# A change to a kernel

A Trainium2 kernel in raw Bass. Each change is traced through the code before it is run; then its result is given, and at the end why.

## The inputs

From the reference program:

~~~python
kernel_name = 'mk_seq_postln_d1_jaxref_r8_4ea00f'
~~~

The reference program's inputs, by name, type and shape:

~~~text
L0_attn_resid: float32 [16, 256, 256]
L0_attn_norm_w: float32 [256]
L0_attn_W_skip: float32 [512, 256]
L0_attn_W_in: float32 [512, 256]
L0_attn_conv_w: float32 [512, 1, 4]
L0_attn_conv_b: float32 [512]
L0_attn_W_d1: float32 [128, 512]
L0_attn_W_d2: float32 [512, 128]
L0_attn_b_d2: float32 [512]
L0_attn_W_Bm: float32 [16, 512]
L0_attn_W_Cm: float32 [16, 512]
L0_attn_A_log: float32 [512, 16]
L0_attn_W_D: float32 [512]
L0_attn_W_out: float32 [256, 512]
L0_ffn_gate_w: float32 [8, 256]
L0_ffn_w_gate: float32 [8, 256, 176]
L0_ffn_w_up: float32 [8, 256, 176]
L0_ffn_w_down: float32 [8, 176, 256]
L0_ffn_shgate_w: float32 [256]
L0_ffn_shw_gate: float32 [256, 352]
L0_ffn_shw_up: float32 [256, 352]
L0_ffn_shw_down: float32 [352, 256]
~~~

## The kernel

This version passes the check below. Parts that the changes do not touch are left out, as marked.

~~~python
from contextlib import ExitStack
import concourse.bass as bass
from concourse import mybir
ALU = mybir.AluOpType
ACT = mybir.ActivationFunctionType
AX = mybir.AxisListType
F32 = mybir.dt.float32
F32R = mybir.dt.float32r
P = 128
EPS = 1e-5
class Group:
    def __init__(self, base, it=None):
        self.base, self.it = base, it
    def __add__(self, d):
        return Group(self.base + d, self.it)
    def count(self, per, k):
        fixed = self.base * per + k
        return fixed if self.it is None else self.it * (2 * per) + fixed
    def held(self, eng, per, k):
        if self.it is None:
            return self.count(per, k)
        reg = eng.alloc_register()
        eng.reg_mov(reg, self.count(per, k))
        return eng.snap(reg)
    def beyond(self, n):
        return self.base >= n
    def index(self):
        return self.base if self.it is None else self.it * 2 + self.base
def build(nc, resid, w_xin, norm_w, conv_w, conv_b, w_d1, w_d2, b_d2, w_bc, a_log, w_dd, w_out,
          w_router, w_gate, w_up, w_down, tri, ident, out):
    NG, L, D = resid.shape
    TT = L // P
    KD = D // P
    E = w_dd.shape[0] * w_dd.shape[1]
    J = E // P
    NS = a_log.shape[2]
    R = w_d2.shape[0]
    TAPS = conv_w.shape[2]
    NX = w_router.shape[2] - 1
    NXS = NX + 1
    FEAT = w_gate.shape[2]
    CH = FEAT // 5
    HX = CH // 2
    STEPS = TT * FEAT // CH
    FT = (FEAT + P - 1) // P
    LAST = FEAT - (FT - 1) * P
    PIECES = ((0, 1, 2, 3), (4, 5, 6, 7), (8, 9, 10), (11, 12, 13))
    NP = TT * len(PIECES)
    QUAD = 4
    NQ = NS // QUAD
    SLOTS = J * NQ
    PAIRS = 2 * SLOTS
    DRING = 2
    TRING = 4
    PR = 8
    LAG = 3
    PJ = NS // 2
    LONG = 1e20
    assert TT == 2 and KD == 2 and J == 4 and FT == 14 and TAPS == 4 and R == P and NX == 8 and CH * 5 == FEAT
    def on_vector(k):
        return k % 4 == 3
    def vector_units(k):
        return sum(on_vector(m) for m in range(k + 1))
    def pool_units(k):
        return k + 1 - vector_units(k)
    VU, PU = vector_units(PAIRS - 1), pool_units(PAIRS - 1)
    def last_step(n):
        t, pieces = n // len(PIECES), PIECES[n % len(PIECES)]
        return t * (STEPS // TT) + (min((pieces[-1] + 1) * P, FEAT) - 1) // CH
    def covering(i):
        t, end = i // (STEPS // TT), (i % (STEPS // TT) + 1) * CH
        return t * len(PIECES) + next(n for n, p in enumerate(PIECES) if min((p[-1] + 1) * P, FEAT) >= end)
    def turned(i):
        return next((n for n in range(NP) if last_step(n) == i), None)
    with ExitStack() as ctx:
        def sb(name, shape, dt=F32):
            return ctx.enter_context(nc.sbuf_tensor(name, shape, dt))
        def ps(name, shape, dt=F32):
            return ctx.enter_context(nc.psum_tensor(name, shape, dt))
        def sem(name):
            return ctx.enter_context(nc.semaphore(name))
# ... lines 82 to 85 left out
        wd1 = sb("wd1", [P, J, R])
        wd2 = sb("wd2", [R, E])
        bd2 = sb("bd2", [P, J])
        wbc = sb("wbc", [P, J, 2 * NS])
        amat = sb("amat", [P, J, NS])
        wdd = sb("wdd", [P, J])
        wout = sb("wout", [P, J, D])
        wrt = sb("wrt", [P, KD, NXS])
        wgh = sb("wgh", [P, KD, FEAT], F32R)
        wgl = sb("wgl", [P, KD, FEAT], F32R)
        wuh = sb("wuh", [P, KD, FEAT], F32R)
        wul = sb("wul", [P, KD, FEAT], F32R)
        wdn = sb("wdn", [P, FT, D])
        lower = sb("lower", [P, NX, NX])
# ... lines 100 to 120 left out
        dbx = sb("dbx", [P, DRING, QUAD, L])
        pr = sb("pr", [P, PR, 2, L])
# ... lines 123 to 135 left out
        hid = sb("hid", [P, FEAT])
        hT = sb("hT", [P, TRING, 4, P])
        ob = sb("ob", [P, TT, D])
        bcd = nc.dram_tensor("bc_scratch", [2, 2 * NS, L], F32, kind="Internal").ap()
# ... lines 140 to 145 left out
        def part(a, *shape):
            n = 1
            for m in shape:
                n *= m
            v = ups[:, a:a + n]
            if len(shape) == 2:
                v = v.rearrange("p (a b) -> p a b", a=shape[0])
            if len(shape) == 3:
                v = v.rearrange("p (a b c) -> p a b c", a=shape[0], b=shape[1])
            return v
        lg = part(0, TT, NXS)
        sgt = part(32, TT, 1)
        ex = part(64, TT, NX)
        top = part(96, TT, NX)
        eq = part(128, TT, NX, NX)
        mv2 = ops[:, 0, 0:2 * TT].rearrange("p (t m) -> p t m", t=TT)
        w0_in = sem("w0_in")
        w_in = sem("w_in")
        wgu_in = sem("wgu_in")
        wf_in = sem("wf_in")
        prep_act = sem("prep_act")
        prep = sem("prep")
        prep_wout = sem("prep_wout")
        PREP = 5
        xr_in = sem("xr_in")
        res_in = sem("res_in")
        bc_st = sem("bc_st")
        b_in = [sem(f"b_in{q}") for q in range(NQ)]
        c_in = [sem(f"c_in{q}") for q in range(NQ)]
        out_st = sem("out_st")
        squares = sem("squares")
# ... lines 177 to 217 left out
        x1T_low = sem("x1T_low")
        wgu_part = sem("wgu_part")
        lg_ps = sem("lg_ps")
        rt1 = sem("rt1")
# ... lines 222 to 225 left out
        g_tanh = sem("g_tanh")
        g_read = sem("g_read")
        u_ps = sem("u_ps")
        h_done = sem("h_done")
        hT_ps = sem("hT_ps")
        hT_read = sem("hT_read")
        dn_ps = sem("dn_ps")
        z2_done = sem("z2_done")
        ln2_stat = sem("ln2_stat")
        ln2_root = sem("ln2_root")
        ln2_inv = sem("ln2_inv")
        out_done = sem("out_done")
        block = ctx.enter_context(nc.Block())
        USES = [
            ("skip0", 1, "S", 0, sk_done, 2, 1),
            ("skip1", 0, "S", 0, sk_done, 2, 2),
            ("xnT", 1, "P", 1, xnT_done, 2, 2),
            ("in0", 1, "P", 1, xa_done, 2, 1),
            ("yb3", 0, "F", -1, yg_done, J, 4),
            ("outp", 0, "F", -1, ln1_inv, 2, 2),
            ("x1T", 0, "F", -1, x1T_low, 1, 1),
            ("in1", 0, "P", 1, xa_done, 2, 2),
            ("yb0", 1, "S", 0, yg_done, J, 1),
            ("d1", 0, "P", 1, d1_read, 2, 2),
            ("d2_0", 0, "P", 1, d2_read, 8, 4),
# ... lines 251 to 256 left out
        PLACE = {u[0]: i for i, u in enumerate(USES)}
        def bank(name):
            return work[USES[PLACE[name]][1]]
        def halves(name):
            return bank(name)[:].rearrange("p (h t) -> p h t", h=2)
        def stages(g):
            if g.it is not None:
                return "RPSFT"
            n = g.base
            return "".join(c for c, m in (("R", n + 2), ("P", n + 1), ("S", n), ("F", n - 1), ("T", n - 2))
                           if 0 <= m < NG)
        def last_reader(name, g):
            i, body = PLACE[name], g
            while True:
                i -= 1
                if i < 0:
                    i, body = len(USES) - 1, body + -1
                    if body.it is None and body.base < -2:
                        return None
                _, b, stage, off, s, per, k = USES[i]
                if b == USES[PLACE[name]][1] and stage in stages(body):
                    return s, (body + off).count(per, k)
        def run(eng, body):
            for n in (-2, -1, 0, 1, 2):
                body(Group(n), n % 2)
            with eng.Fori(0, (NG - 6) // 2) as it:
                body(Group(3, it), 1)
                body(Group(4, it), 0)
            for n in range(NG - 3, NG + 2):
                body(Group(n), n % 2)
        @block.sync
        def _(sp):
            def load_weights():
                for dst, src in ((wd1, w_d1), (wbc, w_bc), (wd2, w_d2), (bd2, b_d2), (amat, a_log),
                                 (wdd, w_dd), (wout, w_out)):
                    sp.dma_start(dst[:], src).then_inc(w_in, 16)
                for dst, src in ((wrt, w_router), (lower, tri)):
                    sp.dma_start(dst[:], src).then_inc(wf_in, 16)
                sp.dma_start(wdn[:, 0:FT - 1, :], w_down[0:(FT - 1) * P, :].rearrange("(f p) d -> p f d", p=P))\
                    .then_inc(wf_in, 16)
                sp.dma_start(wdn[0:LAST, FT - 1, :], w_down[(FT - 1) * P:FEAT, :]).then_inc(wf_in, 16)
            def load_gates(a, b):
                for n in range(a, b):
                    if n:
                        sp.wait_ge(wgu_part, 2 * n)
                    sp.dma_start(hid[:], (w_gate, w_up)[n // KD][:, n % KD, :]).then_inc(wgu_in, 16)
            tokens = resid.rearrange("g (t p) d -> p (g t) d", p=P)
            result = out.rearrange("g (t p) d -> p (g t) d", p=P)
            def body(g, par):
                has, q, r, e = stages(g), g + 1, g + 2, g + -2
                rows_r = tokens[:, bass.ds(sp.snap(r.index() * TT), TT), :] if "R" in has else None
                rows_g = tokens[:, bass.ds(sp.snap(g.index() * TT), TT), :] if "S" in has else None
                rows_e = result[:, bass.ds(sp.snap(e.index() * TT), TT), :] if "T" in has else None
                if g.it is None and g.base == 0:
                    load_gates(0, KD)
                if "R" in has:
                    if "P" in has:
                        sp.wait_ge(xnT_ps, q.count(1, 1))
                    sp.dma_start(xr[:], rows_r).then_inc(xr_in, 16)
                if g.it is None and g.base == -2:
                    load_weights()
                if "S" in has:
                    if "T" in has:
                        sp.wait_ge(z2_done, e.count(1, 1))
                    sp.dma_start(x1[:, par], rows_g).then_inc(res_in, 16)
                if g.it is None and g.base == 0:
                    load_gates(KD, 2 * KD)
                if "P" in has:
                    stored = q.held(sp, 16, 16)
                    used = [g.held(sp, SLOTS, (J - 1) * NQ + n + 1) for n in range(NQ)]
                    ends = [2 * ((J - 1) * NQ + n) + 1 for n in range(NQ)]
                    pool_used = [g.held(sp, PU, pool_units(k)) for k in ends]
                    dve_used = [g.held(sp, VU, vector_units(k)) for k in ends]
                    sp.wait_ge(d1_read, q.count(2, 2))
                    sp.dma_start(bcd[1 - par], bcs[:]).then_inc(bc_st, 16)
                    sp.wait_ge(bc_st, stored)
                    for n in range(NQ):
                        if "S" in has:
                            sp.wait_ge(dbx_full, used[n])
                        sp.dma_start(Bb[:, n * QUAD:(n + 1) * QUAD, :],
                                     bcd[1 - par, n * QUAD:(n + 1) * QUAD, :].unsqueeze(0)
                                     .broadcast_to([P, QUAD, L])).then_inc(b_in[n], 16)
                        if "S" in has:
                            sp.wait_ge(cmul_dve, dve_used[n])
                            sp.wait_ge(cmul_pool, pool_used[n])
                        sp.dma_start(Cb[:, n * QUAD:(n + 1) * QUAD, :],
                                     bcd[1 - par, NS + n * QUAD:NS + (n + 1) * QUAD, :].unsqueeze(0)
                                     .broadcast_to([P, QUAD, L])).then_inc(c_in[n], 16)
                if "T" in has:
                    sp.wait_ge(out_done, e.count(2, 2))
                    sp.dma_start(rows_e, ob[:]).then_inc(out_st, 16)
# ... lines 348 to 350 left out
        def _(pe):
            mm = nc.tensor.matmul
            def turn(dst, src, start, stop):
                return mm(dst, src, idn[:], start=start, stop=stop, is_transpose=True, skip_group_check=True)
            def take(name, g):
                w = last_reader(name, g)
                if w is not None:
                    pe.wait_ge(w[0], w[1])
            def body(g, par):
                has, q, f, e = stages(g), g + 1, g + -1, g + -2
                qar = 1 - par
                def xnorm_turn():
                    pe.wait_ge(xn_done, q.count(2, 2))
                    take("xnT", g)
                    w = bank("xnT")[:].rearrange("p (k t) -> p k t", k=KD)
                    for k in range(KD):
                        for t in range(TT):
                            last = turn(w[:, k, t * P:(t + 1) * P], xr[:, t, k * P:(k + 1) * P], True, True)
                    last.then_inc(xnT_ps, 1)
                def in_proj(i):
                    if i == 0:
                        pe.wait_ge(xnT_done, q.count(2, 2))
                    take(f"in{i}", g)
                    w = halves(f"in{i}")
                    for h in range(2):
                        j = 2 * i + h
                        for k in range(KD):
                            last = mm(w[:, h, :], wxin[:, k, j * P:(j + 1) * P], xnT[:, k, :],
                                      start=(k == 0), stop=(k == KD - 1))
                    last.then_inc(in_ps, 1)
                def skip(i):
                    take(f"skip{i}", g)
                    w = halves(f"skip{i}")
                    for h in range(2):
                        j = J + 2 * i + h
                        for k in range(KD):
                            last = mm(w[:, h, :], wxin[:, k, j * P:(j + 1) * P], xnT[:, k, :],
                                      start=(k == 0), stop=(k == KD - 1))
                    last.then_inc(skip_ps, 1)
                def d1():
                    if g.it is None and g.base == -1:
                        pe.wait_ge(w_in, 16 * 7)
                    pe.wait_ge(xa_done, q.count(2, 2))
                    take("d1", g)
                    w = bank("d1")
                    for j in range(J):
                        mm(w[:, 0:L], wd1[:, j, :], xa[:, qar, j, :], start=(j == 0), stop=(j == J - 1))
                def bc():
                    w = bank("d1")
                    for j in range(J):
                        last = mm(w[0:2 * NS, L:2 * L], wbc[:, j, :], xa[:, qar, j, :],
                                  start=(j == 0), stop=(j == J - 1))
                    last.then_inc(d1_ps, 1)
                def d2(i):
                    if i == 0:
                        pe.wait_ge(d1_read, q.count(2, 1))
                    take(f"d2_{i}", g)
                    w = halves(f"d2_{i}")
                    for h in range(2):
                        j = 2 * i + h
                        last = mm(w[:, h, :], wd2[:, j * P:(j + 1) * P], r1[:], start=True, stop=True)
                    last.then_inc(d2_ps, 1)
                def y_back(gr, j):
                    pe.wait_ge(yT_copied, gr.count(J, j + 1))
                    take(f"yb{j}", g)
                    w = bank(f"yb{j}")
                    for t in range(TT):
                        last = turn(w[:, t * P:(t + 1) * P], yTs[:, j % 2, t, :], True, True)
                    last.then_inc(yb_ps, 1)
                def out_proj(t):
                    if t == 0:
                        if g.it is None and g.base == 1:
                            pe.wait_ge(wf_in, 16 * 4)
                            pe.wait_ge(wgu_part, 4 * KD)
                            pe.wait_ge(prep_wout, 1)
                        pe.wait_ge(yg_done, f.count(J, J))
                        take("outp", g)
                    w = bank("outp")[:].rearrange("p (t d) -> p t d", t=TT)
                    for j in range(J):
                        last = mm(w[:, t, :], sk[:, qar, j, t * P:(t + 1) * P], wout[:, j, :],
                                  start=(j == 0), stop=(j == J - 1))
                    if t == TT - 1:
                        last.then_inc(outp_ps, 1)
                def x1_turn():
                    pe.wait_ge(x1_done, f.count(2, 2))
                    take("x1T", g)
                    w = bank("x1T")[:].rearrange("p (k t) -> p k t", k=KD)
                    for k in range(KD):
                        for t in range(TT):
                            last = turn(w[:, k, t * P:(t + 1) * P], x1[:, qar, t, k * P:(k + 1) * P], True, True)
                    last.then_inc(x1T_ps, 1)
                def router():
                    pe.wait_ge(x1T_low, f.count(1, 1))
                    if f.beyond(1):
                        pe.wait_ge(hT_read, f.count(NP, 0))
                    for t in range(TT):
                        for k in range(KD):
                            for n, x in enumerate((x1Th, x1Tl)):
                                last = mm(lg[:, t, :], x[:, k, t * P:(t + 1) * P].bitcast(F32), wrt[:, k, :],
                                          start=(k == 0 and n == 0), stop=(k == KD - 1 and n == 1),
                                          skip_group_check=True)
                    last.then_inc(lg_ps, 1)
                def in_parts(dst, i, whi, wlo):
                    t, a = i // (STEPS // TT), i % (STEPS // TT) * CH
                    for k in range(KD):
                        for n, (w, x) in enumerate(((whi, x1Th), (wlo, x1Th), (whi, x1Tl))):
                            last = mm(dst, x[:, k, t * P:(t + 1) * P], w[:, k, a:a + CH],
                                      start=(k == 0 and n == 0), stop=(k == KD - 1 and n == 2),
                                      skip_group_check=True)
                    return last
                def gate(f, i):
                    if i == 0:
                        pe.wait_ge(x1T_low, f.count(1, 1))
                    if i or f.beyond(1):
                        pe.wait_ge(g_read, f.count(STEPS, i))
                    in_parts(gps[:], i, wgh, wgl).then_inc(g_ps, 1)
                def up(f, i):
                    if i == 0:
                        pe.wait_ge(rt2, f.count(RT2, RT2))
                    elif turned(i - 1) is None:
                        pe.wait_ge(h_done, f.count(STEPS, i))
                    else:
                        pe.wait_ge(hT_read, f.count(NP, turned(i - 1) + 1))
                    in_parts(ups[:, 0:CH], i, wuh, wul).then_inc(u_ps, 1)
                def rows_of(p):
                    return P if p < FT - 1 else LAST
                def hid_turn(f, n):
                    pe.wait_ge(h_done, f.count(STEPS, last_step(n) + 1))
                    for m, p in enumerate(PIECES[n % len(PIECES)]):
                        last = turn(ups[0:rows_of(p), m * P:(m + 1) * P], hid[:, p * P:p * P + rows_of(p)], True, True)
                    last.then_inc(hT_ps, 1)
                def down(f, n):
                    t, pieces = n // len(PIECES), PIECES[n % len(PIECES)]
                    pe.wait_ge(hT_read, f.count(NP, n + 1))
                    if n == 0 and f.beyond(1):
                        pe.wait_ge(ln2_inv, f.count(2, 0))
                    for m, p in enumerate(pieces):
                        last = mm(ops[:, t, :], hT[0:rows_of(p), n % TRING, m, :], wdn[0:rows_of(p), p, :],
                                  start=(p == 0), stop=(p == FT - 1), skip_group_check=True)
                    last.then_inc(dn_ps, 1)
                def sum_states(gr, k):
                    j, first, final = k // PJ, k % PJ == 0, k % PJ == PJ - 1
                    if first:
                        if j or gr.beyond(1):
                            pe.wait_ge(yT_copied, gr.count(J, j))
                        pe.wait_ge(xd_done, gr.count(J, j + 1))
                        for t in range(TT):
                            turn(yT[:, j % 2, t, :], xd[:, j % 2, t * P:(t + 1) * P], t == 0, False)
                    if on_vector(k):
                        pe.wait_ge(cmul_dve, gr.count(VU, vector_units(k)))
                    else:
                        pe.wait_ge(cmul_pool, gr.count(PU, pool_units(k)))
                    for n in range(2):
                        for t in range(TT):
# ... lines 505 to 551 left out
                for s in range(2 * SLOTS):
                    for half, stage, do in work_of:
                        if half == s and any(c in has for c in stage):
                            do()
                    if "S" in has and s >= LAG:
                        sum_states(g, s - LAG)
                    if "F" in has and s < LAG:
                        sum_states(f, PAIRS - LAG + s)
            pe.wait_ge(w0_in, 16 * 5)
            run(pe, body)
        @block.scalar
        def _(act):
            af = nc.scalar.activation
            for dst, src in ((wxin, w_xin), (idn, ident), (normw, norm_w), (convw, conv_w), (convb, conv_b)):
                act.dma_start(dst[:], src).then_inc(w0_in, 16)
            act.wait_ge(prep, PREP)
            def body(g, par):
                has, q, r, f, e = stages(g), g + 1, g + 2, g + -1, g + -2
                qar = 1 - par
                def exp_alog():
                    if g.it is None and g.base == -1:
                        act.wait_ge(w_in, 16 * 7)
                        af(amat[:], amat[:], ACT.Exp).then_inc(prep_act, 1)
                def mean_square():
                    act.wait_ge(xr_in, r.count(16, 16))
                    if "P" in has:
                        act.wait_ge(rms_root, r.count(1, 0))
                    for t in range(TT):
                        af(sqd[:], xr[:, t, :], ACT.Square, scale=float(D) ** -0.5,
                           accum_out=msq[:, t:t + 1]).then_inc(squares, 1)
                        act.wait_ge(squares, r.count(2, t + 1))
                def rms_sqrt():
                    af(root[:, 0, :], msq[:], ACT.Sqrt, bias=eps[:]).then_inc(rms_root, 1)
                def normalise():
                    act.wait_ge(rms_inv, r.count(1, 1))
                    for t in range(TT):
                        af(xr[:, t, :], xr[:, t, :], ACT.Copy, scale=inv[:, 0, t:t + 1]).then_inc(xn_done, 1)
                def copy_xnT():
                    act.wait_ge(xnT_ps, q.count(1, 1))
                    if "S" in has:
                        act.wait_ge(skip_ps, g.count(2, 2))
                    w = bank("xnT")[:].rearrange("p (k t) -> p k t", k=KD)
                    for k in range(KD):
                        af(xnT[:, k, :], w[:, k, :], ACT.Copy, scale=normw[:, k:k + 1]).then_inc(xnT_done, 1)
                def conv_first(i):
                    act.wait_ge(in_ps, q.count(2, i + 1))
                    if i == 0 and g.base >= 0:
                        act.wait_ge(dx_done, q.count(2, 0))
                    w = halves(f"in{i}")
                    af(xin[:, 2 * i:2 * i + 2, TAPS - 1:], w, ACT.Copy).then_inc(conv_in, 1)
                    act.wait_ge(conv_in, q.count(6, 3 * i + 1))
                    for h in range(2):
                        j = 2 * i + h
                        af(w[:, h, :], w[:, h, :], ACT.Identity, bias=convb[:, j:j + 1],
                           scale=convw[:, j, TAPS - 1:TAPS]).then_inc(conv_in, 1)
                def conv_sig(i):
                    act.wait_ge(conv_step, q.count(12, 6 * i + 6))
                    af(spz[:, 2 * i:2 * i + 2, :], halves(f"in{i}"), ACT.Tanh).then_inc(conv_tanh, 1)
                def copy_d1():
                    act.wait_ge(d1_ps, q.count(1, 1))
                    if g.base >= 0:
                        act.wait_ge(bc_st, q.count(16, 0))
                    w = bank("d1")
                    af(r1[:], w[:, 0:L], ACT.Copy).then_inc(d1_read, 1)
                    af(bcs[:], w[0:2 * NS, L:2 * L], ACT.Copy).then_inc(d1_read, 1)
                def softplus_parts(i):
# ... lines 618 to 623 left out
                    for h in range(2):
                        j = 2 * i + h
                        af(spz[:, j, :], w[:, h, :], ACT.Abs, bias=bd2[:, j:j + 1]).then_inc(d2_read, 1)
                        af(dx[:, qar, j, :], w[:, h, :], ACT.Relu, bias=bd2[:, j:j + 1]).then_inc(d2_read, 1)
                def softplus_exp():
                    act.wait_ge(d2_read, q.count(8, 8))
                    af(spz[:], spz[:], ACT.Exp, scale=-1.0).then_inc(sp_exp, 1)
                def softplus_log():
                    act.wait_ge(sp_exp, q.count(1, 1))
                    af(spl, spz[:], ACT.Ln, bias=1.0).then_inc(sp_ln, 1)
                def softplus_one(i):
                    act.wait_ge(sp_exp, q.count(1, 1))
                    w = last_reader(f"sp{i}", g)
                    if w is not None:
                        act.wait_ge(w[0], w[1])
                    af(halves(f"sp{i}"), spz[:, 2 * i:2 * i + 2, :], ACT.Identity, bias=1.0).then_inc(sp_one, 1)
                def copy_delta(i):
                    act.wait_ge(dx_done, q.count(2, i + 1))
                    af(dlt[:, qar, 2 * i:2 * i + 2, 1:], halves(f"sp{i}")[:, :, 1:], ACT.Copy).then_inc(dlt_done, 1)
                def weigh_direct(j):
                    act.wait_ge(xa_done, g.count(2, j // 2 + 1))
                    if j >= 2 or g.beyond(1):
                        act.wait_ge(summed, g.count(PAIRS, PJ * (j - 2) + 1))
                    if g.it is None and g.base == 0 and j == 0:
                        act.wait_ge(w_in, 16 * 7)
                    af(xd[:, j % 2, :], xa[:, par, j, :], ACT.Copy, scale=wdd[:, j:j + 1]).then_inc(xd_done, 1)
                def skip_sig(i):
                    act.wait_ge(skip_ps, g.count(2, i + 1))
                    if "F" in has:
                        act.wait_ge(outp_ps, f.count(1, 0))
                    af(sk[:, par, 2 * i:2 * i + 2, :], halves(f"skip{i}"), ACT.Tanh, scale=0.5).then_inc(skip_tanh, 1)
                def copy_yT(gr, j):
                    act.wait_ge(summed, gr.count(PAIRS, PJ * (j + 1)))
                    if j >= 2 or gr.beyond(1):
                        act.wait_ge(yb_ps, gr.count(J, j - 1))
                    af(yTs[:, j % 2], yT[:, j % 2], ACT.Copy).then_inc(yT_copied, 1)
                def decay(k):
                    j, m = k // PJ, k % 2
                    if k == 0:
                        if g.it is None and g.base == 0:
                            act.wait_ge(prep_act, 2)
                    if k % (2 * PJ) == 0:
# ... lines 666 to 677 left out
                def ln1_sqrt():
                    act.wait_ge(ln1_stat, f.count(4, 4))
                    af(root[:, 2, :], mv1[:, :, 1], ACT.Sqrt, bias=eps[:]).then_inc(ln1_root, 1)
                def ln1_norm():
                    act.wait_ge(ln1_inv, f.count(2, 2))
                    for t in range(TT):
                        af(x1[:, qar, t, :], x1[:, qar, t, :], ACT.Identity, bias=shift[:, 0, t:t + 1],
                           scale=inv[:, 2, t:t + 1]).then_inc(x1_done, 1)
                def ln2_sqrt():
                    act.wait_ge(ln2_stat, e.count(4, 4))
                    af(root[:, 1, :], mv2[:, :, 1], ACT.Sqrt, bias=eps[:]).then_inc(ln2_root, 1)
                def ln2_norm():
                    act.wait_ge(ln2_inv, e.count(2, 2))
                    for t in range(TT):
                        af(ob[:, t, :], ob[:, t, :], ACT.Identity, bias=shift[:, 1, t:t + 1],
                           scale=inv[:, 1, t:t + 1]).then_inc(out_done, 1)
                def copy_x1T():
                    act.wait_ge(x1T_ps, f.count(1, 1))
                    af(x1Th[:].rearrange("p k t -> p (k t)"), bank("x1T")[:], ACT.Copy).then_inc(x1T_done, 1)
                def route_exp():
                    act.wait_ge(rt1, f.count(2, 2))
                    af(exs[:], ex, ACT.Exp).then_inc(rt_exp, 1)
                    af(ex, ex, ACT.Exp).then_inc(rt_exp, 1)
                    af(sgt, lg[:, :, NX:NXS], ACT.Tanh, scale=0.5).then_inc(rt_exp, 1)
                def gate_sig(f, i):
                    act.wait_ge(g_ps, f.count(STEPS, i + 1))
                    if i >= STEPS // TT or f.beyond(1):
                        act.wait_ge(hT_ps, f.count(NP, covering(i) - len(PIECES) + 1))
                    a = i % (STEPS // TT) * CH
                    af(hid[:, a:a + CH], gps[:], ACT.Tanh, scale=0.5).then_inc(g_tanh, 1)
                def copy_hT(f, n):
                    act.wait_ge(hT_ps, f.count(NP, n + 1))
                    if n >= TRING or f.beyond(1):
                        act.wait_ge(dn_ps, f.count(NP, n - TRING + 1))
                    m = len(PIECES[n % len(PIECES)])
                    af(hT[:, n % TRING, 0:m, :].rearrange("p m t -> p (m t)"), ups[:, 0:m * P],
                       ACT.Copy).then_inc(hT_read, 1)
# ... lines 715 to 774 left out
        def _(pool):
            def body(g, par):
                has, q = stages(g), g + 1
                qar = 1 - par
                def drive(gr, gpar, c):
                    j, qd = c // NQ, c % NQ
                    if c % (2 * NQ) == 0:
                        pool.wait_ge(dx_done, gr.count(2, c // (2 * NQ) + 1))
                    if j == 0:
                        pool.wait_ge(b_in[qd], gr.count(16, 16))
                    if c >= DRING or gr.beyond(1):
                        pool.wait_ge(scan_done, gr.count(PAIRS, 2 * (c - DRING + 1)))
                    nc.gpsimd.tensor_tensor(
                        dbx[:, c % DRING], dx[:, gpar, j, :].unsqueeze(1).broadcast_to([P, QUAD, L]),
                        Bb[:, qd * QUAD:(qd + 1) * QUAD, :], ALU.mult).then_inc(dbx_full, 1)
                def weigh(k):
                    n = 2 * (k % PJ)
                    pool.wait_ge(scan_done, g.count(PAIRS, k + 1))
                    if k < PJ and k % 2 == 0:
                        pool.wait_ge(c_in[k // 2], g.count(16, 16))
                    nc.gpsimd.tensor_tensor(pr[:, k % PR], pr[:, k % PR], Cb[:, n:n + 2, :], ALU.mult)\
                        .then_inc(cmul_pool, 1)
                for s in range(2 * SLOTS):
                    if "S" in has and s % 2 == 0 and s < 2 * SLOTS - 2:
                        drive(g, par, s // 2 + 1)
                    if "S" in has and not on_vector(s):
                        weigh(s)
                if "P" in has:
                    drive(q, qar, 0)
            run(pool, body)
        @block.vector
        def _(dve):
            ts, tt, stt = nc.vector.tensor_scalar, nc.vector.tensor_tensor, nc.vector.scalar_tensor_tensor
            nc.vector.memset(xin[:, :, 0:TAPS - 1], 0.0).then_inc(prep, 1)
            nc.vector.memset(dlt[:, :, :, 0:1], LONG).then_inc(prep, 1)
            nc.vector.memset(eps[:], EPS).then_inc(prep, 1)
            dve.wait_ge(w0_in, 16 * 5)
            ts(convw[:], convw[:], 0.5, None, ALU.mult).then_inc(prep, 1)
            ts(convb[:], convb[:], 0.5, None, ALU.mult).then_inc(prep, 1)
            def negate_a():
                dve.wait_ge(w_in, 16 * 7)
                ts(wout[:], wout[:], 0.5, None, ALU.mult).then_inc(prep_wout, 1)
                dve.wait_ge(prep_act, 1)
                ts(amat[:], amat[:], 100.0 / LONG, -1.0, ALU.max, ALU.mult).then_inc(prep_act, 1)
            def body(g, par):
                has, q, r, f, e = stages(g), g + 1, g + 2, g + -1, g + -2
                qar = 1 - par
                def rms_invert():
                    dve.wait_ge(rms_root, r.count(1, 1))
                    nc.vector.reciprocal(inv[:, 0, :], root[:, 0, :]).then_inc(rms_inv, 1)
                def conv(i, tap):
                    w = halves(f"in{i}")
                    for h in range(2):
                        j = 2 * i + h
                        n = 6 * i + 2 * tap + h
                        if tap == 0:
                            dve.wait_ge(conv_in, q.count(6, 3 * i + 3))
                        else:
                            dve.wait_ge(conv_step, q.count(12, n - 1))
                        stt(w[:, h, :], xin[:, j, tap:tap + L], convw[:, j, tap:tap + 1], w[:, h, :],
                            ALU.mult, ALU.add).then_inc(conv_step, 1)
                def conv_silu(i):
                    dve.wait_ge(conv_tanh, q.count(2, i + 1))
                    if g.base >= 1:
                        dve.wait_ge(xd_done, g.count(J, 0))
                    stt(xa[:, qar, 2 * i:2 * i + 2, :], spz[:, 2 * i:2 * i + 2, :], 1.0, halves(f"in{i}"),
                        ALU.add, ALU.mult).then_inc(xa_done, 1)
                def softplus_loss(i):
                    w = halves(f"sp{i}")
                    dve.wait_ge(sp_one, q.count(2, i + 1))
                    stt(w, w, 1.0, spz[:, 2 * i:2 * i + 2, :], ALU.subtract, ALU.subtract).then_inc(sp_step, 1)
                def softplus_positive(i):
                    w = halves(f"sp{i}")
                    dve.wait_ge(sp_step, q.count(6, 3 * i + 1))
                    tt(w, dx[:, qar, 2 * i:2 * i + 2, :], w, ALU.subtract).then_inc(sp_step, 1)
                def delta(i):
                    w = halves(f"sp{i}")
                    dve.wait_ge(sp_ln, q.count(1, 1))
                    dve.wait_ge(sp_step, q.count(6, 3 * i + 2))
                    tt(w, spl[:, 2 * i:2 * i + 2, :], w, ALU.add).then_inc(sp_step, 1)
                def delta_x(i):
                    dve.wait_ge(sp_step, q.count(6, 3 * i + 3))
                    tt(dx[:, qar, 2 * i:2 * i + 2, :], halves(f"sp{i}"), xa[:, qar, 2 * i:2 * i + 2, :],
                       ALU.mult).then_inc(dx_done, 1)
                def skip_silu(i):
                    dve.wait_ge(skip_tanh, g.count(2, i + 1))
                    half = sk[:, par, 2 * i:2 * i + 2, :]
                    stt(half, half, 1.0, halves(f"skip{i}"), ALU.add, ALU.mult).then_inc(sk_done, 1)
                def y_gate(gr, gpar, j):
                    dve.wait_ge(yb_ps, gr.count(J, j + 1))
                    dve.wait_ge(sk_done, gr.count(2, j // 2 + 1))
                    tt(sk[:, gpar, j, :], bank(f"yb{j}")[:, 0:L], sk[:, gpar, j, :], ALU.mult).then_inc(yg_done, 1)
                def split_x1():
                    dve.wait_ge(x1T_done, f.count(1, 1))
                    tt(x1Tl[:], bank("x1T")[:].rearrange("p (k t) -> p k t", k=KD), x1Th[:].bitcast(F32),
                       ALU.subtract).then_inc(x1T_low, 1)
                mv1 = bank("outp")[:, 0:2 * TT].rearrange("p (t m) -> p t m", t=TT)
                def res_norm_stats():
# ... lines 873 to 877 left out
                    for t in range(TT):
                        nc.vector.bn_stats(st1[:, t, :], x1[:, qar, t, :]).then_inc(ln1_stat, 1)
                    for t in range(TT):
                        need = f.held(dve, 4, t + 1)
                        dve.wait_ge(prep, PREP)
                        dve.wait_ge(ln1_stat, need)
                        nc.vector.bn_aggr(mv1[:, t, :], st1[:, t, :]).then_inc(ln1_stat, 1)
                def ln1_invert():
                    dve.wait_ge(ln1_root, f.count(1, 1))
                    nc.vector.reciprocal(inv[:, 2, :], root[:, 2, :]).then_inc(ln1_inv, 1)
                    dve.wait_ge(ln1_inv, f.count(2, 1))
                    stt(shift[:, 0, :], mv1[:, :, 0], -1.0, inv[:, 2, :], ALU.mult, ALU.mult).then_inc(ln1_inv, 1)
                def route_max():
                    dve.wait_ge(lg_ps, f.count(1, 1))
                    nc.vector.tensor_reduce(lmax[:], lg[:, :, 0:NX], AX.X, ALU.max).then_inc(rt1, 1)
                    dve.wait_ge(rt1, f.count(2, 1))
                    tt(ex, lg[:, :, 0:NX], lmax[:].unsqueeze(2).broadcast_to([P, TT, NX]),
                       ALU.subtract).then_inc(rt1, 1)
                def route_top2():
                    step = [0]
                    def then(ins):
                        step[0] += 1
                        ins.then_inc(rt2, 1)
                    def settle():
                        dve.wait_ge(rt2, f.count(RT2, step[0]))
# ... lines 903 to 924 left out
                def glu_gate(f, i):
                    a = i % (STEPS // TT) * CH
                    dve.wait_ge(g_tanh, f.count(STEPS, i + 1))
                    stt(hid[:, a:a + CH], hid[:, a:a + CH], 1.0, gps[:], ALU.add, ALU.mult).then_inc(g_read, 1)
                def glu_up(f, i):
                    t, c = i // (STEPS // TT), i % (STEPS // TT)
                    dve.wait_ge(g_read, f.count(STEPS, i + 1))
                    dve.wait_ge(u_ps, f.count(STEPS, i + 1))
                    if i == 0:
                        dve.wait_ge(rt2, f.count(RT2, RT2))
                    parts = ((2 * c, 0, HX), (2 * c + 1, HX, CH)) if 2 * c < NX else ((NX, 0, CH),)
                    for x, a, b in parts:
                        seg = hid[:, c * CH + a:c * CH + b]
                        last = stt(seg, ups[:, a:b], comb[:, t, x:x + 1], seg, ALU.mult, ALU.mult)
                    last.then_inc(h_done, 1)
                def out_stats():
                    dve.wait_ge(dn_ps, e.count(NP, NP))
                    if e.beyond(1):
                        dve.wait_ge(out_st, e.count(16, 0))
                    tt(ob[:], x1[:, par], ops[:], ALU.add).then_inc(z2_done, 1)
                    dve.wait_ge(z2_done, e.count(1, 1))
                    for t in range(TT):
                        nc.vector.bn_stats(st2[:, t, :], ob[:, t, :]).then_inc(ln2_stat, 1)
                    for t in range(TT):
                        need = e.held(dve, 4, t + 1)
                        dve.wait_ge(prep, PREP)
                        dve.wait_ge(ln2_stat, need)
                        nc.vector.bn_aggr(mv2[:, t, :], st2[:, t, :]).then_inc(ln2_stat, 1)
                def ln2_invert():
                    dve.wait_ge(ln2_root, e.count(1, 1))
                    nc.vector.reciprocal(inv[:, 1, :], root[:, 1, :]).then_inc(ln2_inv, 1)
                    dve.wait_ge(ln2_inv, e.count(2, 1))
                    stt(shift[:, 1, :], mv2[:, :, 0], -1.0, inv[:, 1, :], ALU.mult, ALU.mult).then_inc(ln2_inv, 1)
                mul, add = ALU.mult, ALU.add
                def constants():
                    if g.it is None and g.base == -1:
                        negate_a()
                def split_weights(n):
                    if g.it is None and g.base == 0:
                        whi, wlo = ((wgh, wgl), (wuh, wul))[n // KD]
                        dve.wait_ge(wgu_in, 16 * (n + 1))
                        nc.vector.tensor_copy(whi[:, n % KD, :], hid[:]).then_inc(wgu_part, 1)
                        dve.wait_ge(wgu_part, 2 * n + 1)
                        tt(wlo[:, n % KD, :], hid[:], whi[:, n % KD, :].bitcast(F32),
                           ALU.subtract).then_inc(wgu_part, 1)
                def scan(k):
                    c, n = k // 2, 2 * (k % 2)
                    if n == 0:
                        dve.wait_ge(dbx_full, g.count(SLOTS, c + 1))
                    dve.wait_ge(dA_full, g.count(PAIRS, k + 1))
                    decays = dA[k % 2][:].rearrange("p n t -> p (n t)")
                    if on_vector(k):
                        states = decays
                    else:
                        states = pr[:, k % PR].rearrange("p n t -> p (n t)")
                        if k >= PR or g.beyond(1):
                            dve.wait_ge(summed, g.count(PAIRS, k - PR + 1))
                    nc.vector.tensor_tensor_scan(
                        states, decays, dbx[:, c % DRING, n:n + 2, :].rearrange("p n t -> p (n t)"), 0.0, mul, add)\
                        .then_inc(scan_done, 1)
                def weigh(k):
                    n = 2 * (k % PJ)
                    dve.wait_ge(scan_done, g.count(PAIRS, k + 1))
                    if k >= PR or g.beyond(1):
                        dve.wait_ge(summed, g.count(PAIRS, k - PR + 1))
                    if k < PJ:
                        dve.wait_ge(c_in[k // 2], g.count(16, 16))
                    tt(pr[:, k % PR], dA[k % 2][:], Cb[:, n:n + 2, :], mul).then_inc(cmul_dve, 1)
                work_of = [
                    (0, "S", lambda: skip_silu(0)),
                    (1, "T", lambda: glu_up(e, 6)),
                    (3, "S", lambda: skip_silu(1)),
                    (3, "T", lambda: glu_gate(e, 7)),
                    (3, "S", lambda: split_weights(0)),
                    (4, "F", lambda: y_gate(f, qar, 3)),
                    (6, "S", lambda: split_weights(1)),
                    (6, "P", lambda: conv(0, 0)),
                    (6, "T", lambda: glu_up(e, 7)),
                    (6, "P", lambda: conv(0, 1)),
                    (6, "T", lambda: glu_gate(e, 8)),
                    (7, "F", lambda: res_norm_stats()),
                    (7, "T", lambda: glu_up(e, 8)),
                    (8, "F", lambda: ln1_invert()),
                    (9, "T", lambda: glu_gate(e, 9)),
                    (10, "T", lambda: glu_up(e, 9)),
                    (11, "F", lambda: split_x1()),
                    (11, "P", lambda: conv(0, 2)),
                    (12, "P", lambda: conv_silu(0)),
                    (14, "P", lambda: conv(1, 0)),
                    (14, "F", lambda: glu_gate(f, 0)),
                    (15, "P", lambda: conv(1, 1)),
                    (16, "P", lambda: conv(1, 2)),
                    (17, "F", lambda: route_max()),
                    (17, "P", lambda: conv_silu(1)),
                    (17, "T", lambda: out_stats()),
                    (17, "F", lambda: glu_gate(f, 1)),
                    (18, "F", lambda: route_top2()),
                    (19, "F", lambda: glu_gate(f, 2)),
                    (19, "T", lambda: ln2_invert()),
                    (19, "F", lambda: glu_up(f, 0)),
                    (20, "S", lambda: split_weights(2)),
                    (20, "F", lambda: glu_up(f, 1)),
                    (21, "R", lambda: rms_invert()),
                    (21, "S", lambda: y_gate(g, par, 0)),
                    (22, "F", lambda: glu_gate(f, 3)),
                    (23, "F", lambda: glu_up(f, 2)),
                    (24, "S", lambda: y_gate(g, par, 1)),
                    (25, "P", lambda: softplus_loss(0)),
                    (26, "P", lambda: softplus_positive(0)),
                    (26, "S", lambda: split_weights(3)),
                    (27, "P", lambda: delta(0)),
                    (27, "F", lambda: (glu_up(f, 3), glu_gate(f, 4))),
                    (27, "P", lambda: (softplus_loss(1), delta_x(0), softplus_positive(1))),
                    (28, "F", lambda: glu_up(f, 4)),
                    (29, "P", lambda: delta(1)),
                    (29, "F", lambda: glu_gate(f, 5)),
                    (30, "P", lambda: delta_x(1)),
                    (31, "F", lambda: glu_gate(f, 6)),
                    (31, "P", lambda: constants()),
                    (31, "F", lambda: glu_up(f, 5)),
                    (31, "S", lambda: y_gate(g, par, 2)),
                ]
                for s in range(2 * SLOTS):
                    for half, stage, do in work_of:
                        if half == s and any(c in has for c in stage):
                            do()
                    if "S" in has:
# ... lines 1052 to 1055 left out
_OUT = (16, 256, 256)
def kernel(**inputs):
# ... lines 1058 to 1062 left out
    P = 128
    def rows(w):
        n = w.shape[0] // P
        return np.ascontiguousarray(w.reshape(n, P, -1).swapaxes(0, 1))
    attn = lambda n: a["L0_attn_" + n]
    ffn = lambda n: a["L0_ffn_" + n]
    NX, D, H = ffn("w_gate").shape
    HS = ffn("shw_gate").shape[1]
    tri = np.ascontiguousarray(np.broadcast_to(np.tril(np.ones((NX, NX), np.float32), -1), (P, NX, NX)))
# ... lines 1072 to 1095 left out
    args = [nc.dram_tensor(k, v.shape, _mybir.dt.from_np(v.dtype), kind="ExternalInput").ap()
            for k, v in arrays.items()]
    args.append(nc.dram_tensor("out_dram", _OUT, _mybir.dt.float32, kind="ExternalOutput").ap())
# ... lines 1099 to 1102 left out
~~~

## The check

Each version is built for the chip and then run in the instruction-level simulator with its race detector on. The run must end, and the outputs must be finite and agree with the reference within bounds. A version can fail by a data race, a semaphore race, a deadlock, NaN or inf, wrong values, a read of memory that it has not written, or a refusal by the build. The simulator fills memory that was never written with NaN and refuses most reads of bytes that still belong to an earlier tile.

## Change 1, to the kernel above

~~~diff
--- before.py
+++ after.py
@@ -235,6 +235,9 @@
         ln2_root = sem("ln2_root")
         ln2_inv = sem("ln2_inv")
         out_done = sem("out_done")
+        slack = pr[:].rearrange("p k n t -> p (k n t)")
+        staged = (hid[:], slack[:, 0:FEAT], slack[:, FEAT:2 * FEAT],
+                  dbx[:].rearrange("p r n t -> p (r n t)")[:, 0:FEAT])
         block = ctx.enter_context(nc.Block())
         USES = [
             ("skip0", 1, "S", 0, sk_done, 2, 1),
@@ -287,19 +290,15 @@
         @block.sync
         def _(sp):
             def load_weights():
-                for dst, src in ((wd1, w_d1), (wbc, w_bc), (wd2, w_d2), (bd2, b_d2), (amat, a_log),
-                                 (wdd, w_dd), (wout, w_out)):
+                for dst, src in ((wd1, w_d1), (wbc, w_bc), (wd2, w_d2), (bd2, b_d2), (amat, a_log), (wdd, w_dd)):
                     sp.dma_start(dst[:], src).then_inc(w_in, 16)
-                for dst, src in ((wrt, w_router), (lower, tri)):
+                for n in range(2 * KD):
+                    sp.dma_start(staged[n], (w_gate, w_up)[n // KD][:, n % KD, :]).then_inc(wgu_in, 16)
+                for dst, src in ((wout, w_out), (wrt, w_router), (lower, tri)):
                     sp.dma_start(dst[:], src).then_inc(wf_in, 16)
                 sp.dma_start(wdn[:, 0:FT - 1, :], w_down[0:(FT - 1) * P, :].rearrange("(f p) d -> p f d", p=P))\
                     .then_inc(wf_in, 16)
                 sp.dma_start(wdn[0:LAST, FT - 1, :], w_down[(FT - 1) * P:FEAT, :]).then_inc(wf_in, 16)
-            def load_gates(a, b):
-                for n in range(a, b):
-                    if n:
-                        sp.wait_ge(wgu_part, 2 * n)
-                    sp.dma_start(hid[:], (w_gate, w_up)[n // KD][:, n % KD, :]).then_inc(wgu_in, 16)
             tokens = resid.rearrange("g (t p) d -> p (g t) d", p=P)
             result = out.rearrange("g (t p) d -> p (g t) d", p=P)
             def body(g, par):
@@ -307,8 +306,6 @@
                 rows_r = tokens[:, bass.ds(sp.snap(r.index() * TT), TT), :] if "R" in has else None
                 rows_g = tokens[:, bass.ds(sp.snap(g.index() * TT), TT), :] if "S" in has else None
                 rows_e = result[:, bass.ds(sp.snap(e.index() * TT), TT), :] if "T" in has else None
-                if g.it is None and g.base == 0:
-                    load_gates(0, KD)
                 if "R" in has:
                     if "P" in has:
                         sp.wait_ge(xnT_ps, q.count(1, 1))
@@ -319,8 +316,6 @@
                     if "T" in has:
                         sp.wait_ge(z2_done, e.count(1, 1))
                     sp.dma_start(x1[:, par], rows_g).then_inc(res_in, 16)
-                if g.it is None and g.base == 0:
-                    load_gates(KD, 2 * KD)
                 if "P" in has:
                     stored = q.held(sp, 16, 16)
                     used = [g.held(sp, SLOTS, (J - 1) * NQ + n + 1) for n in range(NQ)]
@@ -389,7 +384,7 @@
                     last.then_inc(skip_ps, 1)
                 def d1():
                     if g.it is None and g.base == -1:
-                        pe.wait_ge(w_in, 16 * 7)
+                        pe.wait_ge(w_in, 16 * 6)
                     pe.wait_ge(xa_done, q.count(2, 2))
                     take("d1", g)
                     w = bank("d1")
@@ -420,7 +415,7 @@
                 def out_proj(t):
                     if t == 0:
                         if g.it is None and g.base == 1:
-                            pe.wait_ge(wf_in, 16 * 4)
+                            pe.wait_ge(wf_in, 16 * 5)
                             pe.wait_ge(wgu_part, 4 * KD)
                             pe.wait_ge(prep_wout, 1)
                         pe.wait_ge(yg_done, f.count(J, J))
@@ -570,7 +565,7 @@
                 qar = 1 - par
                 def exp_alog():
                     if g.it is None and g.base == -1:
-                        act.wait_ge(w_in, 16 * 7)
+                        act.wait_ge(w_in, 16 * 6)
                         af(amat[:], amat[:], ACT.Exp).then_inc(prep_act, 1)
                 def mean_square():
                     act.wait_ge(xr_in, r.count(16, 16))
@@ -645,7 +640,7 @@
                     if j >= 2 or g.beyond(1):
                         act.wait_ge(summed, g.count(PAIRS, PJ * (j - 2) + 1))
                     if g.it is None and g.base == 0 and j == 0:
-                        act.wait_ge(w_in, 16 * 7)
+                        act.wait_ge(w_in, 16 * 6)
                     af(xd[:, j % 2, :], xa[:, par, j, :], ACT.Copy, scale=wdd[:, j:j + 1]).then_inc(xd_done, 1)
                 def skip_sig(i):
                     act.wait_ge(skip_ps, g.count(2, i + 1))
@@ -801,6 +796,15 @@
                         weigh(s)
                 if "P" in has:
                     drive(q, qar, 0)
+            def split_weights(n):
+                whi, wlo = ((wgh, wgl), (wuh, wul))[n // KD]
+                pool.wait_ge(wgu_in, 16 * (n + 1))
+                nc.gpsimd.tensor_copy(whi[:, n % KD, :], staged[n]).then_inc(wgu_part, 1)
+                pool.wait_ge(wgu_part, 2 * n + 1)
+                nc.gpsimd.tensor_tensor(wlo[:, n % KD, :], staged[n], whi[:, n % KD, :].bitcast(F32),
+                                        ALU.subtract).then_inc(wgu_part, 1)
+            for n in range(2 * KD):
+                split_weights(n)
             run(pool, body)
         @block.vector
         def _(dve):
@@ -812,7 +816,7 @@
             ts(convw[:], convw[:], 0.5, None, ALU.mult).then_inc(prep, 1)
             ts(convb[:], convb[:], 0.5, None, ALU.mult).then_inc(prep, 1)
             def negate_a():
-                dve.wait_ge(w_in, 16 * 7)
+                dve.wait_ge(wf_in, 16 * 5)
                 ts(wout[:], wout[:], 0.5, None, ALU.mult).then_inc(prep_wout, 1)
                 dve.wait_ge(prep_act, 1)
                 ts(amat[:], amat[:], 100.0 / LONG, -1.0, ALU.max, ALU.mult).then_inc(prep_act, 1)
@@ -959,14 +963,6 @@
                 def constants():
                     if g.it is None and g.base == -1:
                         negate_a()
-                def split_weights(n):
-                    if g.it is None and g.base == 0:
-                        whi, wlo = ((wgh, wgl), (wuh, wul))[n // KD]
-                        dve.wait_ge(wgu_in, 16 * (n + 1))
-                        nc.vector.tensor_copy(whi[:, n % KD, :], hid[:]).then_inc(wgu_part, 1)
-                        dve.wait_ge(wgu_part, 2 * n + 1)
-                        tt(wlo[:, n % KD, :], hid[:], whi[:, n % KD, :].bitcast(F32),
-                           ALU.subtract).then_inc(wgu_part, 1)
                 def scan(k):
                     c, n = k // 2, 2 * (k % 2)
                     if n == 0:
@@ -995,9 +991,7 @@
                     (1, "T", lambda: glu_up(e, 6)),
                     (3, "S", lambda: skip_silu(1)),
                     (3, "T", lambda: glu_gate(e, 7)),
-                    (3, "S", lambda: split_weights(0)),
                     (4, "F", lambda: y_gate(f, qar, 3)),
-                    (6, "S", lambda: split_weights(1)),
                     (6, "P", lambda: conv(0, 0)),
                     (6, "T", lambda: glu_up(e, 7)),
                     (6, "P", lambda: conv(0, 1)),
@@ -1022,7 +1016,6 @@
                     (19, "F", lambda: glu_gate(f, 2)),
                     (19, "T", lambda: ln2_invert()),
                     (19, "F", lambda: glu_up(f, 0)),
-                    (20, "S", lambda: split_weights(2)),
                     (20, "F", lambda: glu_up(f, 1)),
                     (21, "R", lambda: rms_invert()),
                     (21, "S", lambda: y_gate(g, par, 0)),
@@ -1031,7 +1024,6 @@
                     (24, "S", lambda: y_gate(g, par, 1)),
                     (25, "P", lambda: softplus_loss(0)),
                     (26, "P", lambda: softplus_positive(0)),
-                    (26, "S", lambda: split_weights(3)),
                     (27, "P", lambda: delta(0)),
                     (27, "F", lambda: (glu_up(f, 3), glu_gate(f, 4))),
                     (27, "P", lambda: (softplus_loss(1), delta_x(0), softplus_positive(1))),
~~~

### Trace

1. Hunks in diff order.
 - `staged` names four sources: `hid[:]`, `pr` elements 0:FEAT, `pr` elements FEAT:2*FEAT, `dbx` elements 0:FEAT.
 - `load_weights`: `w_in` now counts six DMAs. Four gate/up DMAs on `wgu_in` are added. `wout` moves to `wf_in`, which now counts five. `load_gates` and its two calls go, with their `wait_ge(wgu_part, 2 * n)`.
 - `d1`, `exp_alog` and `weigh_direct` wait `w_in` 96. `out_proj` waits `wf_in` 80.
 - Pool gains `split_weights(0..3)` before `run`, writing wgh, wgl, wuh, wul and raising `wgu_part`.
 - `negate_a` waits `wf_in` 80 instead of `w_in` 112.
 - Vector loses `split_weights` and its four entries in `work_of`.

2. Do the views fit? FT = 14 gives FEAT above 1664 and at most 1792. `pr` holds 8*2*256 = 4096 elements per partition, and 2*FEAT is at most 3584. `dbx` holds 2*4*256 = 2048, at least FEAT. No new memory is allocated. Each view is contiguous fp32, so its start is a multiple of 4 bytes. The `pr` and `dbx` views stay inside their own tensors.

3. Do the new totals match? On `w_in`: wd1, wbc, wd2, bd2, amat, wdd, so 6*16 = 96. Its printed waits are all 96. On `wf_in`: wout, wrt, lower and two wdn pieces, so 5*16 = 80, with waits of 80. `wout` is read by `negate_a` after `wait_ge(wf_in, 16 * 5)`, and PE reads it after `prep_wout`. `wdd` remains in the six. Each of these waits asks for the full total, so the completion order inside the group does not matter. The wait in `softplus_parts` is partly left out and cannot be inspected.

4. Are the pool operands legal? `tensor_copy` and `tensor_tensor` have SBUF operands only, and the Trainium skill's GPSIMD reference forbids PSUM alone. Outputs are the F32R tensors that Vector wrote before, with the same dtypes. The Trainium skill does not say how a Pool write to F32R rounds. The subtract uses the written hi value, so lo holds what is left of it. The copy-to-subtract dependence is closed by `pool.wait_ge(wgu_part, 2 * n + 1)`: values 1, 3, 5, 7.

5. Can `pr` be overwritten while Pool still reads it? The first writer is `scan(0)` in body 0, behind `dve.wait_ge(dbx_full, g.count(SLOTS, c + 1))`. That needs the drive of slot 0, issued by Pool at the end of body -1, after all the splits. Pool's wait for `wgu_part` 7 in split 3 means both instructions of split 2 have completed, so staged[1] and staged[2] are free before any drive.

6. Can `dbx` be overwritten early? The last reader is split 3's subtract on Pool. The next writer is `drive(q, qar, 0)` on Pool, with the same partitions for each core. The Trainium skill's GPSIMD reference says a core starts instruction N+1 after its own share of N, and every core reads and writes only its own 16 partitions here, so read then write holds. Later drives follow the same queue.

7. Is `hid` free before `gate_sig(f, 0)` writes it? In body 1 PE passes `wait_ge(wgu_part, 4 * KD)` = 8 in `out_proj(0)`. The gate of group 0 needs `x1T_low`, which follows `out_proj`. `gate_sig` then waits `g_ps`. All eight increments precede it, which also protects the reads of wgh through wul.

8. Is there a deadlock? SP in body -2 issues the xr load and then all weight DMAs without any wait. Pool's splits need `wgu_in` up to 64 and `wgu_part` from Pool itself. Only then does Pool start body -1, which others need from `dbx_full` on. Vector's `negate_a` at half 31 of body -1 needs DMAs already issued. No cycle appears.

9. Does each split wait for its own DMA? Issue side: `for n in range(2 * KD): sp.dma_start(staged[n], ...).then_inc(wgu_in, 16)`, four back to back with nothing between. Wait side: `pool.wait_ge(wgu_in, 16 * (n + 1))`, values 16, 32, 48, 64. The old code held at most one in flight, because DMA n waited for `wgu_part` 2n. Now, at value 16, hid's DMA may have posted 12 of its 16 increments while `pr`'s DMA posted 4. The wait passes and `tensor_copy(wgh[:, 0, :], hid[:])` reads partitions that have not landed.

10. Does issue on one SP queue settle that? The Trainium skill's DMA page states that two in-flight DMAs sharing one semaphore can pass the intermediate wait before the earlier one has landed, and that completion is not FIFO per issuing engine. So 16, 32 and 48 can be met by different increments, and only 64 is sound. Pool starts waiting at once from the kernel's start, so the four are genuinely in flight together during the wait. By contrast the quads of Bb and Cb, also issued close together, carry one semaphore each: `b_in{q}` and `c_in{q}`.

11. Could a checker accept such sharing? `res_in` gives a hint to the contrary of step 10. In body 1 "T" is absent, so SP issues the group 1 x1 load with no printed wait on the consumption of group 0's. A whole body of waits lies between them, so group 0's load is likely long complete, unlike the four here. The wait inside `res_norm_stats` is left out. This leaves some room for a checker that treats one queue as ordered. In that case the version has nothing else wrong in the printed lines.

12. Weighing. Totals, views, reuse of `pr`, `dbx` and `hid`, and progress all close. The one open place is `wgu_in`: waits for 16, 32 and 48 with up to four unordered DMAs incrementing it. The memory race on `hid` and `pr` is its consequence; the ambiguous semaphore wait is met first. Expected: a semaphore race on `wgu_in`, with some chance of a pass if same-queue DMAs are held to be ordered.

Verdict before the run: it fails with a semaphore race (chance of passing: 34 in 100).

### Result

The version failed with a semaphore race.

~~~text
SemaphoreRace: Pool (I-6948) waits for semaphore $102 wgu_in >= 16, which can be met by SP (I-59) (incremented it to 16) and also by SP (I-62) (incremented it to 64): on hardware the wait may pass after either.
~~~

## Trying a fix

Steps 9 and 10 found it: Pool's `wgu_in >= 16` at I-6948 can be met by I-59 or by I-62, which reaches 64. Every split must await all four unordered loads; the total 64 does this for 16, 32 and 48 alike, without new semaphores.

~~~diff
--- before.py
+++ after.py
@@ -799,5 +799,5 @@
             def split_weights(n):
                 whi, wlo = ((wgh, wgl), (wuh, wul))[n // KD]
-                pool.wait_ge(wgu_in, 16 * (n + 1))
+                pool.wait_ge(wgu_in, 16 * 2 * KD)
                 nc.gpsimd.tensor_copy(whi[:, n % KD, :], staged[n]).then_inc(wgu_part, 1)
                 pool.wait_ge(wgu_part, 2 * n + 1)
~~~

KD is 2, so each split waits for 64, the sum of all four increments, and no subset of the DMAs can satisfy it. SP issues the four loads in body -2 without waiting on Pool, so no cycle arises. The remaining risk is a second fault hidden until now: an alias of `pr`, `dbx` or `hid` in left-out lines, or the rounding of Pool's F32R output. The printed orders close, so a pass is likely. Chance of passing: 85 in 100.

The patched version failed with a data race.

~~~text
RaceCondition: Single-core race (core 0)
WRITE(dbx) without proper synchronization with prior op READ(dbx) which is Pool instruction #13, but this WRITE is only synchronized with Pool instructions through #12.
Prior Instruction I-6962 :  PL TensorTensor wait:S[wgu_part]>=7 out=[dt.float32r@wul_set+1760:[[3520, 128], [1, 1760]]] in=[dt.float32@dbx_set:[[2048, 128], [1, 1760]], dt.float32@wuh_set+1760:[[3520, 128], [1, 1760]]] op=AluOpType.subtract  update:S[wgu_part]++1
Current Instruction I-6965 :  PL TensorTensor wait:S[b_in0]>=16 out=[dt.float32@dbx_set:[[2048, 128], [1, 1024]]] in=[dt.float32@dx_set:[[2048, 128], [0, 4], [1, 256]], dt.float32@Bb_set:[[4096, 128], [1, 1024]]] op=AluOpType.mult  update:S[dbx_full]++1
~~~

### A second try, on top of the first

The first fault is gone, and another that it hid now shows. The prior operation, I-6962, is split 3's subtract on Pool, reading `dbx` elements 0 to 1759 and raising `wgu_part` to 8. The current one, I-6965, is `drive(q, qar, 0)` of body -1, writing elements 0 to 1023. Its waits cover `dx_done` and `b_in0`; Pool's last wait on its own splits is 7, met by split 3's copy, instruction #12. Nothing awaits #13. Change 1 set this off by placing the fourth source in `dbx`; step 6 relied on queue order. A repair can await count 8 before the first drive. Placed before `run(pool, body)`, it covers every later write of `dbx`, and through `dbx_full` Vector's writes of `pr`.

~~~diff
--- before.py
+++ after.py
@@ -806,4 +806,5 @@
             for n in range(2 * KD):
                 split_weights(n)
+            pool.wait_ge(wgu_part, 4 * KD)
             run(pool, body)
         @block.vector
~~~

The four splits raise `wgu_part` eight times, all on Pool and before the new wait, so 8 requires instruction #13 to have finished and cannot deadlock. I-6965 is then ordered after the read. Scans follow through `dbx_full`, and `hid` stays behind PE's own wait for 8. What remains is a hidden fault in left-out lines or a numerical difference from Pool's rounding, neither of which the printed code suggests. Chance of passing: 87 in 100.

The patched version passed the check.

The run confirms both edits together; the patched version was not run on a chip. `16 * 2 * KD` orders more than needed, giving up the overlap of earlier splits with later loads. "Every split must await all four unordered loads" holds only while the four share one semaphore: with a semaphore for each load, split n needs only its own. "Nothing awaits #13" is false: PE awaits `wgu_part` 8 in `out_proj`, too late for `drive`. "The printed orders close" was refuted by the `dbx` race.

## Why change 1 failed

The deciding rule for `wgu_in` is in the Trainium skill's DMA page and agrees with the first message: completion is not FIFO per issuing engine, and two in-flight DMAs on one semaphore can fill each other's count. In the passing kernel `sp.wait_ge(wgu_part, 2 * n)` kept one load in flight. A chip could be harmed too, since the copy may read partitions that have not landed; the page reports such stale reads measured on trn2.

The second fault, on `dbx`, rests on another rule. The checker does not take Pool's program order as completion order: for a pair like this on Pool, the write must follow a wait or an explicit drain that covers the earlier reader, and the message shows the waits reaching only instruction #12. Before the change Vector read its staged weights from `hid`, and no split read `dbx`. By the GPSIMD page's account, each core finishes its share of one instruction before it starts the next; both operands of `dbx` start at partition 0, so on a chip each core would likely read its own partitions before it overwrites them. The second edit therefore mainly meets the checker's rule; the first removes the fault that a chip could meet.

The trace in hindsight. Steps 9 and 10 hold and decided the first failure. The result settles step 11's doubt for these four loads: at this wait the checker does not treat their increments, though of one SP queue, as coming in order. Its remark on `res_in` stays unproved, as part of `res_norm_stats` is left out, and step 3 could not see all of `softplus_parts`.

Step 6 closed the reuse of `dbx` by per-core order on Pool, which the checker does not accept, as the first try's run shows. So step 12's single open place and step 11's finding of nothing else wrong did not stand. Step 5 had the sound form for `pr`: a later wait covered its readers. The same test applied to split 3's subtract finds no wait for 8 on Pool. The patched version has one.

To carry over. When a change removes the waits that kept one DMA in flight and issues several back to back, check every intermediate wait on their shared semaphore. It is sound when each increment that it does not count is ordered after the wait, or after the increments that it counts. Where neither holds, wait for the total of all that may be in flight, or give each in-flight DMA its own semaphore. When it stages data in a reused buffer, check that a wait, direct or through a chain of waits, or an explicit drain covers the last reader's completion before the next write, even when both are on Pool.
